# A change to a kernel

A Trainium2 kernel in Tile. Each change is traced through the code before it is run; then its result is given, and at the end why.

## The inputs

From the reference program:

~~~python
kernel_name = 'mk_conv_seq_d2_conv_nchw512_ba0c9a'
def setup_inputs(seed: int = 0):
    np.random.seed(seed)
    _w = jnp.asarray
    def _rec_inputs():
        import jax
        import jax.numpy as jnp
        _gk = jax.random.key(seed)
        x = -0.0003929 + 0.9999 * jax.random.normal(jax.random.fold_in(_gk, 1), (8, 512, 64, 64), jnp.float32)
        return x
    x = _rec_inputs()
    def _L0_conv_setup():
        import jax, jax.numpy as jnp
        import numpy as np
        B, C, H, W = (8, 512, 64, 64)
        K = 8
        def conv1x1(x, w, b):
            return jnp.einsum('bchw,oc->bohw', x, w) + b[None, :, None, None]
        def maxpool2x2(x):
            b, c, h, w = x.shape
            return x.reshape(b, c, h // 2, 2, w // 2, 2).max(axis=(3, 5))
        key = jax.random.key(seed)
        ks = jax.random.split(key, 9)
        Cqk, Cv = (C // K, C // 2)
        sc = lambda fan_in: 1.0 / np.sqrt(fan_in)
        return {'x': jax.random.normal(ks[0], (B, C, H, W), jnp.float32), 'Wf': jax.random.normal(ks[1], (Cqk, C), jnp.float32) * sc(C), 'bf': jnp.zeros((Cqk,), jnp.float32), 'Wg': jax.random.normal(ks[2], (Cqk, C), jnp.float32) * sc(C), 'bg': jnp.zeros((Cqk,), jnp.float32), 'Wh': jax.random.normal(ks[3], (Cv, C), jnp.float32) * sc(C), 'bh': jnp.zeros((Cv,), jnp.float32), 'Wv': jax.random.normal(ks[4], (C, Cv), jnp.float32) * sc(Cv), 'bv': jnp.zeros((C,), jnp.float32), 'gamma': jnp.float32(0.5)}
    _L0_conv_all = _L0_conv_setup()
    _L0_conv_in = {k: v for k, v in _L0_conv_all.items() if k in ('Wf', 'bf', 'Wg', 'bg', 'Wh', 'bh', 'Wv', 'bv', 'gamma', )}
    del _L0_conv_all
    def _L1_conv_setup():
        import jax, jax.numpy as jnp
        import numpy as np
        PARAM = 10.0
        EPS = 1e-10
        def delu(x):
            return PARAM * jax.nn.relu(x) + jnp.exp(PARAM * jnp.minimum(x, 0.0))
        key = jax.random.key(seed)
        ks = jax.random.split(key, 8)
        B, C, H, W = (8, 512, 64, 64)
        d = C // 8
        x = jax.random.normal(ks[0], (B, C, H, W), dtype=jnp.float32)
        wq = jax.random.normal(ks[1], (d, C), dtype=jnp.float32) * 0.02
        bq = jnp.zeros((d,), dtype=jnp.float32)
        wk = jax.random.normal(ks[2], (d, C), dtype=jnp.float32) * 0.02
        bk = jnp.zeros((d,), dtype=jnp.float32)
        wv = jax.random.normal(ks[3], (C, C), dtype=jnp.float32) * 0.02
        bv = jnp.zeros((C,), dtype=jnp.float32)
        gamma = jnp.zeros((1,), dtype=jnp.float32) + 0.5
        return {'x': x, 'wq': wq, 'bq': bq, 'wk': wk, 'bk': bk, 'wv': wv, 'bv': bv, 'gamma': gamma}
    _L1_conv_all = _L1_conv_setup()
    _L1_conv_in = {k: v for k, v in _L1_conv_all.items() if k in ('wq', 'bq', 'wk', 'bk', 'wv', 'bv', 'gamma', )}
    del _L1_conv_all
    return {
        "x": x,
        "L0_conv_Wf": _L0_conv_in["Wf"],
        "L0_conv_bf": _L0_conv_in["bf"],
        "L0_conv_Wg": _L0_conv_in["Wg"],
        "L0_conv_bg": _L0_conv_in["bg"],
        "L0_conv_Wh": _L0_conv_in["Wh"],
        "L0_conv_bh": _L0_conv_in["bh"],
        "L0_conv_Wv": _L0_conv_in["Wv"],
        "L0_conv_bv": _L0_conv_in["bv"],
        "L0_conv_gamma": _L0_conv_in["gamma"],
        "L1_conv_wq": _L1_conv_in["wq"],
        "L1_conv_bq": _L1_conv_in["bq"],
        "L1_conv_wk": _L1_conv_in["wk"],
        "L1_conv_bk": _L1_conv_in["bk"],
        "L1_conv_wv": _L1_conv_in["wv"],
        "L1_conv_bv": _L1_conv_in["bv"],
        "L1_conv_gamma": _L1_conv_in["gamma"],
    }
~~~

## The kernel

This version passes the check below. Parts that the changes do not touch are left out, as marked.

~~~python
from contextlib import ExitStack
import concourse.bass as bass
import concourse.tile as tile
from concourse import mybir
from concourse._compat import with_exitstack
from concourse.masks import make_identity
F32 = mybir.dt.float32
AF = mybir.ActivationFunctionType
ALU = mybir.AluOpType
AX = mybir.AxisListType
PARAM = 10.0
EPS = 1e-10
P = 128
QP = 32
CH = 512
# ... lines 16 to 38 left out
):
    nc = tc.nc
    B, C, H, W = x.shape
    N = H * W
    D = WfT.shape[1]
    CV = WhT.shape[1]
    KT = C // P
    VT = CV // P
    NCHUNK = N // CH
    M = N // 4
    MT = M // P
    NT = CH // P
    TOTAL = B * NCHUNK
    HN = CH // 2
# ... lines 53 to 55 left out
    const = ctx.enter_context(tc.tile_pool(name="const", bufs=1))
    w_p = const.tile([P, 20, P], F32, name="w_p")
    b_fg = const.tile([P, 1], F32, name="b_fg")
    b_h = const.tile([P, VT], F32, name="b_h")
    w_v = const.tile([P, VT, C], F32, name="w_v")
# ... lines 61 to 72 left out
    kk = const.tile([P, CH], F32, name="kk")
# ... lines 74 to 77 left out
    def winograd_weights(name, a11, a12, a21, a22, shape):
        t = const.tile([P, 4] + shape, F32, name=name)
# ... lines 80 to 86 left out
    def product_weights(w_fg, w_h, spare):
# ... lines 88 to 94 left out
        nc.scalar.copy(w[18], a[0, 3])
        nc.scalar.copy(w[17], a[2, 1])
        nc.scalar.copy(w[11], a[1, 3])
# ... lines 98 to 124 left out
    def load_late():
        of_v = WvT.rearrange("(v k q i) o -> v q i k o", v=VT, k=2, q=2)
        for q in range(2):
            for v in range(VT):
                nc.sync.dma_start(out=w_v[bass.ts(2 * q + v, QP)], in_=of_v[v, q])
# ... lines 130 to 141 left out
    def prepare_late(i):
        if i == 0:
            nc.gpsimd.tensor_scalar(w_v, w_v, g0, None, ALU.mult)
        elif i < 5:
# ... lines 146 to 153 left out
    def run(ctx, general):
# ... lines 155 to 157 left out
        image = ctx.enter_context(tc.tile_pool(name="image", bufs=2))
        qpool = ctx.enter_context(tc.tile_pool(name="qpool", bufs=5))
        work1 = ctx.enter_context(tc.tile_pool(name="work1", bufs=1))
        work = ctx.enter_context(tc.tile_pool(name="work", bufs=2))
        temp = ctx.enter_context(tc.tile_pool(name="temp", bufs=7))
        turned = ctx.enter_context(tc.tile_pool(name="turned", bufs=1))
        small = ctx.enter_context(tc.tile_pool(name="small", bufs=4))
        rows = ctx.enter_context(tc.tile_pool(name="rows", bufs=2, space=bass.MemoryType.DRAM))
        spilled = ctx.enter_context(tc.tile_pool(name="spilled", bufs=12, space=bass.MemoryType.DRAM))
        psum = ctx.enter_context(tc.tile_pool(name="psum", bufs=1, space=bass.MemoryType.PSUM))
        ring = {"next": 0, "of": (0, 8), "steady": False}
        def bank(name, tag=None):
            if tag is None:
                first, n = ring["of"]
                tag = f"m{first + ring['next'] % n}"
                ring["next"] += 1
            return psum.tile([P, CH], F32, tag=tag, name=name)
        def fixed(i, late=None):
            if ring["steady"]:
                return f"m{i}"
            return None if late is None or ring["of"] == (0, 8) else f"m{late}"
        def wide(name, i):
            return bank(name, f"m{4 + i}" if ring["of"] == (0, 4) and i < 4 else None)
        def scratch(name):
            return temp.tile([P, CH], F32, tag="t", name=name)
        if not general:
            w_fg = work1.tile([P, VT, CH], F32, tag="o", name="w_fg").rearrange("p v n -> p (v n)")
            w_fg = w_fg[:, 0:CH].rearrange("p (k n) -> p k n", k=KT)
            nc.scalar.dma_start(out=w_fg[:, :, 0:D], in_=WfT.rearrange("(k p) o -> p k o", p=P))
            nc.scalar.dma_start(out=w_fg[:, :, D : 2 * D], in_=WgT.rearrange("(k p) o -> p k o", p=P))
            w_h = work1.tile([P, 2, CH], F32, tag="r", name="w_h").rearrange("p i n -> p (i n)")
            w_h = w_h.rearrange("p (k n) -> p k n", k=KT)
            nc.scalar.dma_start(out=w_h, in_=WhT.rearrange("(k p) o -> p k o", p=P))
            nc.scalar.dma_start(out=b_fg[0:D], in_=bf.rearrange("(p o) -> p o", o=1))
            nc.scalar.dma_start(out=b_fg[D : 2 * D], in_=bg.rearrange("(p o) -> p o", o=1))
            nc.scalar.dma_start(out=b_h, in_=bh.rearrange("(k p) -> p k", p=P))
# ... lines 194 to 199 stand in the diff
            if a == LEAD - 2:
                x_a[a] = xb.tile([P, KT, CH], F32, tag="xb", name=f"xa_{a}")
            elif a < LEAD - 2 and a % 3 < 2:
                if a == 0:
                    x_a["early"] = work1.tile([P, 2, KT, CH], F32, tag="E", name="x_early")
                x_a[a] = x_a["early"][:, a % 3]
            else:
                x_a[a] = xa.tile([P, KT, CH], F32, tag="xa", name=f"xa_{a}")
            if a == 0:
                for k in range(KT):
                    nc.sync.dma_start(out=x_a[a][:, k, :], in_=xr[b, :, k, bass.ts(j, CH)])
            else:
                if a == 1 and not general:
                    nc.gpsimd.tensor_copy(x_a[a][0:1, 0, 0:1], w_fg[0:1, 0, 2 * D - 1 : 2 * D])
                nc.sync.dma_start(out=x_a[a], in_=xr[b, :, :, bass.ts(j, CH)])
        def waits(s):
            return TOTAL - NCHUNK <= s < TOTAL - 1
        def load_b(s):
            b, j = divmod(s, NCHUNK)
            if waits(s - 1) and s % 2:
                x_b[s] = xa.tile([P, KT, CH], F32, tag="xa", name=f"xb_{s}")
            else:
                x_b[s] = xb.tile([P, KT, CH], F32, tag="xb", name=f"xb_{s}")
            nc.sync.dma_start(out=x_b[s], in_=xr[b, :, :, bass.ts(j, CH)])
        st = {}
# ... lines 225 to 231 stand in the diff
                src.rearrange("p (a r b c) -> p a b r c", r=2, b=W // 2, c=2),
                AX.XY, ALU.max,
            )
        def image_of(a):
            b, j = divmod(a, NCHUNK)
            if j == 0 and b not in st:
                st[b] = {
                    "g": image.tile([P, MT // 2, P], F32, tag="g", name=f"g_{b}"),
                    "vT": image.tile([P, MT, CV], F32, tag="vT", name=f"vT_{b}"),
                    "ks": image.tile([P, NCHUNK], F32, tag="ks", name=f"ks_{b}"),
                    "G": image.tile([P, C], F32, tag="G", name=f"G_{b}"),
                }
            return st[b]
# ... lines 245 to 273 left out
        def a_conv(a):
            b, j = divmod(a, NCHUNK)
            v, slots, chains, acc, todo = {}, {}, {}, {}, []
            def at(t, fn, *args):
                todo.append((t, fn, args))
            def rows_of(t):
                return t.rearrange("p (y w) -> p y w", w=W)
            def operand(name):
                if name not in v:
                    if name[0] == "b":
                        v[name] = parity(x_a[a][:, int(name[1]), :], int(name[2]))
                    else:
                        t, i = divmod(B_SLOT[name], 2)
                        if s_early and a % 2:
                            t, i = B_SLOT[name] // 4, B_SLOT[name] % 4
                            if t not in slots:
                                slots[t] = blocks(f"v{t}_{a}", f"T{t + 1}")
                        elif t not in slots:
                            slots[t] = work1.tile([P, 2, HN], F32, tag=f"B{t}", name=f"v{t}_{a}")
# ... lines 293 to 295 left out
            def sums(first, last):
                for i, (to_, x, y, op) in enumerate(B_SUMS[first:last]):
                    e = nc.vector if s_early and first == 0 else nc.gpsimd
                    e.tensor_tensor(operand(to_), operand(x), operand(y), op)
            def product(p):
                c = CHAIN[p]
                if p in HEADS:
                    tag = HEADS[p] - 4 * (s_early and a % 2)
                    chains[c] = bank(f"{c}_{a}", f"m{tag}")[:, 0:HN]
# ... lines 305 to 310 left out
            def into(to_, c, op):
                nc.vector.tensor_tensor(to_, to_, chains[c], op)
            def first_20():
                tag = "o" if s_early and a % 2 else "h"
                acc["h"] = work1.tile([P, 2, VT, HN], F32, tag=tag, name=f"h_{a}")
                nc.scalar.activation(h(2, 0), chains["A"], AF.Identity, bias=b_h[:, 1:2])
            def first_01():
                acc["fg"] = scratch(f"fg_{a}")[:, 0:HN]
                nc.scalar.copy(acc["fg"], chains["B"])
# ... lines 320 to 338 left out
            def out_f():
                f = acc["f"] = scratch(f"fs_{a}")
# ... lines 341 to 343 left out
                nc.scalar.copy(parity(f[0:D], 1), rows_of(acc["fg"][0:D]))
                spills[a] = f
            def out_pool():
                vp = vps[a] = work1.tile([P, VT, P], F32, tag="vp", name=f"vp_{a}")
                m = scratch(f"hm_{a}").rearrange("p (v n) -> p v n", v=VT)
# ... lines 349 to 371 left out
            if s_early:
                zeroth[a] = todo[0]
                first = [todo[1]] + [x for x in todo if x[1] in (first_20, first_01, first_11_21)]
                first += [x for x in todo if x[1] is product and x[2][0] in (1, 3, 8, 14, 17, 2, 4)]
                first += todo[-3:]
                todo[:] = [x for x in todo if x not in first][1:]
                firsts[a] = sorted(first, key=lambda x: x[0])
# ... lines 379 to 394 left out
        def a_direct(a):
            b, j = divmod(a, NCHUNK)
            todo, m = [], []
            def product(k):
                if k == 0:
                    m[:] = [bank(f"F{i}_{a}") for i in range(3)]
# ... lines 401 to 403 left out
            def evict():
                f = spills[a] = scratch(f"fs_{a}")
                nc.scalar.activation(f, m[0], AF.Identity, bias=b_fg)
                h = m_sb["h"] = scratch(f"h0_{a}").rearrange("p (v n) -> p v n", v=VT)
                for v in range(VT):
# ... lines 409 to 414 left out
            def out():
                h, f = m_sb["h"], spills[a]
                for v in range(VT):
# ... lines 418 to 421 left out
                vp = vps[a] = work1.tile([P, VT, P], F32, tag="vp", name=f"vp_{a}")
                h = h.rearrange("p v (n c) -> p c v n", c=2)
                nc.vector.tensor_tensor(vp, h[:, 0], h[:, 1], ALU.max)
                up = slice(D, 2 * D)
                g = scratch(f"gr_{a}")[:, 0:HN]
                nc.vector.tensor_tensor(
                    parity_rows(g[up]), parity(f[up], 0), parity(f[up], 1), ALU.max
                )
                g = g.rearrange("p (n c) -> p c n", c=2)
                nc.vector.tensor_tensor(
                    image_of(a)["g"][half(j % 2), j // 2, :], g[up, 0], g[up, 1], ALU.max
                )
            for k in range(KT):
                todo.append((17.9 + 0.1 * k, product, (k,)))
# ... lines 436 to 445 stand in the diff
        def load_f(n):
            f = work1.tile([P, CH], F32, tag="f", name=f"f_{n}")
            for e in range(2):
                nc.sync.dma_start(out=f[half(e)], in_=fs[n])
            fs[n] = f
        def flip_v(a):
            u = flipped["v", a] = work1.tile([P, NT, CV // NT], F32, tag="vf", name=f"vf_{a}")
            nc.vector.transpose(
                u.rearrange("p q (v i) -> p v q i", v=VT), vps[a].rearrange("p v (q i) -> p v q i", q=NT)
# ... lines 455 to 462 stand in the diff
            for v in range(VT):
                nc.tensor.transpose(vT[:, bass.ts(v, P)], vps[a][:, v, :], ident)
            nc.scalar.copy(
                st[b]["vT"][:, j, :].rearrange("p (q v i) -> p v q i", q=NT, v=VT),
                vT[:, 0:CV].rearrange("p (v q i) -> p v q i", v=VT, q=NT),
            )
        def sums_of_v(b):
            hm = MT // 2
            a11, a12, a21, a22 = (
                st[b]["vT"][:, bass.ts(j, hm), bass.ts(i, P)] for i in range(2) for j in range(2)
            )
            s1, s2, s3, s4 = (
                work1.tile([P, hm, P], F32, tag=f"S{i}", name=f"S{i}_{b}") for i in range(1, 5)
# ... lines 476 to 481 left out
            st[b]["v7"] = {1: a11, 2: a12, 3: s4, 4: a22, 5: s1, 6: s2, 7: s3}
        def exponentials():
            if "E" not in late:
                late["E"] = work1.tile([P, MT, CH], F32, tag="E", name="E")
            return late["E"]
        def weigh(s, i):
            g = st[s // NCHUNK]["g"]
            sc = [wide(f"s_{s}_{i}_{e}", 2 * i + e) for e in range(2)]
# ... lines 490 to 495 left out
        def weigh_general(s, t):
            g = st[s // NCHUNK]["g"]
            sc = [bank(f"s_{s}_{t}_{e}") for e in range(2)]
# ... lines 499 to 503 left out
            for e in range(2):
                nmaxs.append(small.tile([P, 1], F32, tag="nmax", name=f"nmax_{s}_{t}_{e}"))
# ... lines 506 to 509 left out
            for e in range(2):
                p = scratch(f"p_{s}_{t}_{e}")
                nc.scalar.activation(p, sc[e], AF.Exp, bias=nmaxs[0])
                tr = bank(f"tr_{s}_{t}_{e}").rearrange("p (i n) -> p i n", n=P)
# ... lines 514 to 520 left out
        def sum_of_e(s, m):
            if m == 2:
                r = sums[s] = work1.tile([P, 2, CH], F32, tag="r", name=f"r_{s}")
                nc.vector.tensor_tensor(r, es[s][:, 0:2, :], es[s][:, 2:4, :], ALU.add)
            elif m < MT:
# ... lines 526 to 529 left out
        def by_quarters(s):
            return s < TOTAL - NCHUNK
        def total(s):
# ... lines 533 to 537 left out
            for i in range(NT):
                nc.tensor.matmul(
                    pt[bass.ts(i, QP), :], ones[:, 0:QP], sums[s][:, 0, bass.ts(i, P)],
                    start=True, stop=True,
                )
        def invert(s):
            if by_quarters(s):
                rq[s] = work1.tile([P, P], F32, tag="rq", name=f"rq_{s}")
# ... lines 546 to 548 left out
        def spread_inverses(s):
            d = rows.tile([NT, P], F32, tag="rd", name=f"rd_{s}")
            nc.sync.dma_start(out=d, in_=rq[s][0:P:QP, :])
            u = rtots[s] = work1.tile([P, CH], F32, tag="rb", name=f"rb_{s}")
            nc.sync.dma_start(out=u, in_=d.rearrange("(o i) n -> o (i n)", o=1).to_broadcast([P, CH]))
        def spread_now(s):
            rtots[s] = bank(f"rtot_{s}", "m3")
            for i in range(NT):
                row = ident[:, i * QP : i * QP + 1].to_broadcast([P, P])
                nc.tensor.matmul(
                    rtots[s][:, bass.ts(i, P)], row, rq[s], start=True, stop=True
                )
        def look(s):
            pt = totals[s]
            nc.scalar.activation(pt, pt, AF.Copy, accum_out=chk[:, 0, s : s + 1])
            nc.scalar.activation(pt, rq[s], AF.Copy, accum_out=chk[:, 1, s : s + 1])
        def block(s, i, j):
            return es[s][:, bass.ts(i, MT // 2), bass.ts(j, HN)]
        def normalize_block(s, i, j):
            b = block(s, i, j)
# ... lines 569 to 576 stand in the diff
                te[s][6] = blocks(f"T2_{s}", "T2")
                nc.vector.tensor_tensor(te[s][6], block(s, 1, 1), te[s][5], ALU.subtract)
            elif i == 3:
                te[s][7] = blocks(f"T3_{s}", "T3")
                nc.vector.tensor_tensor(te[s][7], block(s, 1, 1), block(s, 0, 1), ALU.subtract)
            else:
                te[s][4] = blocks(f"T4_{s}", "T4")
                (nc.gpsimd if ring["steady"] else nc.vector).tensor_tensor(te[s][4], te[s][6], block(s, 1, 0), ALU.subtract)
        def attend(s, at, ts):
            v7, hm, m = st[s // NCHUNK]["v7"], MT // 2, {}
            def product(i):
                more = i in (6, 7)
                if not more:
                    m[i] = bank(f"M{i}_{s}", fixed(*{1: (1,), 2: (0, 0), 3: (2, 2), 4: (1, 1), 5: (6,)}[i]))[:, 0:HN]
                a = m[{6: 2, 7: 3}.get(i, i)]
                for k in range(hm):
                    nc.tensor.matmul(
                        a, v7[i][:, k, :], te[s][i][:, k, :], start=not more and k == 0,
                        stop=k == hm - 1, skip_group_check=more,
                    )
                if i == 2:
                    m["u"] = scratch(f"m_{s}")
                    nc.scalar.copy(m["u"][:, 0:HN], m[2])
                if i == 3:
                    nc.scalar.copy(m["u"][:, HN:CH], m[3])
            def out_2():
                o = os_[s] = work1.tile([P, VT, CH], F32, tag="o", name=f"o_{s}")
# ... lines 604 to 607 left out
            def out_7():
                to[s] = blocks(f"to_{s}", "T2")
                nc.scalar.copy(to[s][:, 2], m[3])
# ... lines 611 to 624 left out
        def project(s, at, t, t_store):
# ... lines 626 to 628 left out
            def product(i):
# ... lines 630 to 635 left out
                if not more:
                    m[i] = bank(f"N{i}_{s}", fixed(*{1: (1, 1), 2: (0,), 4: (3,), 7: (2,)}[i])).rearrange("p (k n) -> p k n", k=2)
# ... lines 638 to 643 left out
            def evict(ij):
                u = scratch(f"n{ij[0]}{ij[1]}_{s}").rearrange("p (k n) -> p k n", k=2)
# ... lines 646 to 659 left out
            def store():
                b, j = divmod(s, NCHUNK)
                nc.sync.dma_start(out=outr[b, :, :, bass.ts(j, CH)], in_=x_b[s])
            last = s + LEAD >= TOTAL
            for i, n, n_last in ((1, 0, 0), (2, 1, 1), (4, 2, 2), (6, 4.4, 3), (7, 5.4, 4), (5, 7.4, 6), (3, 9.4, 9)):
                at(t + 0.86 * (n_last if last else n), product, i)
            t_evict, t_add = ((3.45, 6.05), (5.6, 6.3, 8.2, 8.6)) if last else ((4.6, 7.2), (6.2, 6.7, 8.5, 8.9))
# ... lines 667 to 676 left out
        def features(s):
# ... lines 678 to 684 left out
            pks[s] = pk
        def features_exp(s):
            e, pk = s % 2, pks[s]
            ex, r = pks[s] = scratch(f"e_{s}"), scratch(f"r_{s}")
            nc.scalar.activation(ex, pk, AF.Exp, bias=b10_kq[:, e : e + 1], scale=PARAM)
            nc.scalar.activation(r, pk, AF.Relu, bias=b10_kq[:, e : e + 1], scale=PARAM)
        def features_sum(s):
            b, j = divmod(s, NCHUNK)
            ex, r = pks[s]
            if j % 2 == 0:
                qq[s // 2] = qpool.tile([P, CH], F32, tag="qq", name=f"qq_{s // 2}")
            nc.vector.scalar_tensor_tensor(
                kk, ex, 1.0, r, ALU.min, ALU.add, accum_out=st[b]["ks"][:, j : j + 1]
            )
        def copy_q(s):
            q = half(1 - s % 2)
# ... lines 701 to 732 stand in the diff
                if t < NT // 2:
                    nc.vector.tensor_copy(xTs[s][:, t], src)
                else:
                    nc.scalar.copy(xTs[s][:, t], src)
        def turn_k(s):
            pt = bank(f"pkT_{s}").rearrange("p (t n) -> p t n", n=P)
            for t in range(NT):
                nc.tensor.transpose(pt[:, t, :], kk[:, bass.ts(t, P)], ident)
            kTs[s] = work.tile([P, NT, D], F32, tag="kT", name=f"kT_{s}")
            nc.scalar.copy(kTs[s], pt[:, :, half(s % 2)])
        def gather(s, at, t, t_out):
            b, j = divmod(s, NCHUNK)
            G, m = st[b]["G"], {}
            def product():
                pg = m["pg"] = bank(f"pg_{s}", fixed(0))
                for t in range(NT):
                    nc.tensor.matmul(
                        pg[half(t % 2), :], kTs[s][:, t, :], xTs[s][:, t],
# ... lines 751 to 759 left out
        def load_wv1(b):
            if b < B - 1:
                w = yc.tile([P, KT, C], F32, tag="y", name=f"w_v1_{b}")
            else:
                w = image.tile([P, KT, C], F32, tag="vT", name=f"w_v1_{b}")
            st[b]["w_v1"] = w
            nc.sync.dma_start(out=w, in_=wv1r)
        def start_kb(b):
            s = st[b]
# ... lines 769 to 780 left out
                )
        def turn_G_now(b, at, t):
            s = st[b]
            def product():
                pt = bank(f"pGT_{b}").rearrange("p (k d) -> p k d", d=P)[:, :, 0:D]
                for k in range(KT):
                    nc.tensor.matmul(
                        pt[:, k, :], s["G"][:, bass.ts(k, P)], two, start=True, stop=True
                    )
                gT = s["gT"] = work1.tile([P, KT, D], F32, tag="gT", name=f"gT_{b}")
                nc.scalar.mul(gT, pt, g1)
            at(t, product)
        def turn_G(b, at, ts):
# ... lines 794 to 807 stand in the diff
                g = gT.rearrange("p k (h i) -> p h k i", h=2)
                nc.vector.tensor_tensor(g, g2[:, 0], g2[:, 1], ALU.add)
                nc.vector.tensor_scalar(gT, gT, g1, None, ALU.mult)
            for t, fn in zip(ts, (flip, move, out)):
                at(t, fn)
        def make_KV(b, at, t, t_out, t_copy):
            s = st[b]
            hc = C // 2
            def product():
                pkv = s["pkv"] = bank(f"pkv_{b}")
                for k in range(KT):
                    for h in range(2):
                        nc.tensor.matmul(
# ... lines 821 to 823 left out
            def out():
                kv = s["kv"] = work1.tile([P, C], F32, tag="kv", name=f"kv_{b}")
# ... lines 826 to 832 left out
            def copy():
                kv = s["kv"]
                nc.scalar.copy(kv[half(1), 0:hc], kv[half(0), 0:hc])
            at(t, product)
            at(t_out, out)
            at(t_copy, copy)
        def normalize(pair, at, t, t_invert, t_out):
            m = {}
            def product():
                pd = m["pd"] = bank(f"pd_{pair}", fixed(3))[:, 0:P]
                for i in range(NT):
                    nc.tensor.matmul(
                        pd[bass.ts(i, QP), :], kb[:, D - QP // 2 : D + QP // 2],
                        qq[pair][:, bass.ts(i, P)], start=True, stop=True,
                    )
            def inversion():
                rd = scratch(f"rq_pd_{pair}")[:, 0:P]
                nc.vector.reciprocal(rd, m["pd"])
                d = rows.tile([2 * NT, P], F32, tag="rn", name=f"rn_{pair}_row")
                nc.sync.dma_start(out=d, in_=rd[0 : P : QP // 2, :])
                rn = m["rn"] = scratch(f"rn_{pair}")
# ... lines 854 to 859 left out
            def out():
                e = nc.gpsimd if ring["steady"] else nc.vector
                e.tensor_tensor(qq[pair], qq[pair], m["rn"], ALU.mult)
# ... lines 863 to 865 left out
        def finish(pair, ks, at, t, t_out):
            b, jp = divmod(pair, NCHUNK // 2)
            m = {}
            def product():
                kv = st[b]["kv"]
                y = m["y"] = yc.tile([P, 2, 2, CH], F32, tag="y", name=f"y_{pair}_{ks[0]}")
                for i, k in enumerate(ks):
                    for e in (1, 0):
                        pa = wide(f"pa_{pair}_{k}_{e}", 2 * k + e)
                        hf = half(1 - e)
                        nc.tensor.matmul(
                            pa, kv[hf, bass.ts(k, P)], qq[pair][hf, :], start=True, stop=True
                        )
                        nc.scalar.copy(y[:, i, e, :], pa)
# ... lines 880 to 885 left out
            if t_out is None:
# ... lines 887 to 889 left out
        def place(s, *tiles):
            b, j = divmod(s, NCHUNK)
            x_last[s] = []
            for t in tiles:
                k, n = len(x_last[s]), t.shape[1]
                nc.sync.dma_start(out=t, in_=outr[b, :, k : k + n, bass.ts(j, CH)])
                stored.setdefault(s, []).append((t, k, n))
                x_last[s] += [t[:, i, :] for i in range(n)]
        def place_first(s):
            place(s, *(
                work1.tile([P, 2, HN], F32, tag=f"B{k}", name=f"x1_{s}_{k}").rearrange(
                    "p (o i) n -> p o (i n)", o=1
# ... lines 902 to 908 stand in the diff
                    "p (o i) n -> p o (i n)", o=1
                ) for k in range(2)
            ), work1.tile([P, 2, VT, HN], F32, tag="h", name=f"x1_{s}_2").rearrange("p k v n -> p k (v n)"))
        def place_half(s, *tags):
            place(s, *(work1.tile([P, 2, CH], F32, tag=t, name=f"x1_{s}_{t}") for t in tags))
        def place_two(s):
            e = work1.tile([P, MT, CH], F32, tag="E", name=f"x1_{s}")
            place(s, e[:, 0:KT, :])
            place(s + 1, e[:, KT:MT, :])
        def divisors(pair):
            if "d" not in late:
                late["d"] = bank("d").rearrange("p (i t e) -> p i t e", t=NT, e=2)[:, 0 : NCHUNK // 2]
            for t in range(NT):
                nc.tensor.matmul(
                    late["d"][:, pair % (NCHUNK // 2), t, :], qq[pair][:, bass.ts(t, P)],
                    kb[:, 0:P:D], start=True, stop=True,
                )
        def invert_divisors(n):
            if n == 0:
                late["rd"] = small.tile([P, NCHUNK // 2, NT, 2], F32, tag="rd", name="rd")
            i = slice(2 * n, 2 * n + 2)
            nc.vector.reciprocal(late["rd"][:, i], late["d"][:, i])
        def spread(pair):
            u = scratch(f"u_{pair}")
            r = late["rd"][:, pair % (NCHUNK // 2)].rearrange("p t e -> p (t e)")
            nc.scalar.copy(
# ... lines 935 to 939 left out
        def scale(pair):
            nc.vector.tensor_tensor(qq[pair], qq[pair], late[pair], ALU.mult)
        def finish_last(pair, k):
            b, jp = divmod(pair, NCHUNK // 2)
            for e in range(2):
                pa = bank(f"pa_{pair}_{k}_{e}")
                hf = half(1 - e)
                nc.tensor.matmul(
                    pa, st[b]["kv"][hf, bass.ts(k, P)], qq[pair][hf, :], start=True, stop=True
# ... lines 949 to 952 left out
                else:
                    y = scratch(f"y_{pair}_{e}")
                    nc.scalar.copy(y, pa)
                    nc.gpsimd.tensor_tensor(x, x, y, ALU.add)
        def store_last(pair, h):
            for s in (2 * pair, 2 * pair + 1):
                b, j = divmod(s, NCHUNK)
# ... lines 960 to 962 left out
                    if k // (KT // 2) == h:
                        nc.sync.dma_start(out=outr[b, :, k : k + n, bass.ts(j, CH)], in_=t)
        def step(s):
            here, after = 0 <= s < TOTAL, 0 <= s + 1 < TOTAL
            a = s + LEAD
            b, j = divmod(s, NCHUNK)
            b_c = b - 1
            c_here = 0 <= b_c < B
            pair = (b_c * NCHUNK + j) // 2
            work = []
            ring["of"] = (0, 4) if s < 0 else (3, 5) if here else (0, 8)
            ring["steady"] = here and a < TOTAL
# ... lines 975 to 981 stand in the diff
                at(0.0, load_a, a + 2)
            if LEAD <= a + 1 < TOTAL:
                at(32.15, load_a, a + 1)
            if c_here and here and j == 0:
                at(0.6, load_wv1, b_c)
            if here:
                ts = {
                    1: (0.0, None), 2: (1.7, 4.0), 3: (3.45, None), 6: (8.8, 10.7), 7: (10.5, 12.4),
                    4: (12.2, 14.1), 5: (15.8, 17.7),
                } if a <= TOTAL else {
                    1: (0.0, None), 2: (1.7, 4.0), 3: (3.9, None), 6: (14.4, 16.1), 7: (16.2, 17.9),
                    4: (17.9, 19.7), 5: (19.6, 22.5),
                }
# ... lines 995 to 1001 stand in the diff
            if 0 <= s - 1 < TOTAL:
                late_k = waits(s - 1)
                if late_k:
                    at(21.3, features, s - 1)
                    at(24.75, features_exp, s - 1)
                    at(26.2, features_sum, s - 1)
                    at(26.25, copy_q, s - 1)
                elif here:
                    at(11.95 if a <= TOTAL else 0.1, copy_q, s - 1)
                else:
                    at(-0.5, features_exp, s - 1)
# ... lines 1013 to 1026 stand in the diff
                at(5.7 if a < TOTAL else 0.2, start_kb, b_c)
                if a < TOTAL:
                    turn_G(b_c, at, (18.65, 18.75, 38.7))
                else:
                    turn_G_now(b_c, at, 19.5)
                if a >= TOTAL:
                    make_KV(b_c, at, 21.4, 24.2, 24.2)
            if s == TOTAL - NCHUNK:
                at(8.0, late["out"])
            if c_here and here and j == 1 and a <= TOTAL:
                make_KV(b_c, at, 5.5, 5.55, 6.0)
            if c_here and here and j == 0:
                normalize(pair, at, 14.2 if a < TOTAL else 12.65, 15.95 if a < TOTAL else 13.7, 35.9 if a < TOTAL else 38.6)
            if c_here and here and j % 2 == 1 and j < NCHUNK - 1:
                normalize(pair + 1, at, 14.2 if a <= TOTAL else 12.65, 15.95 if a < TOTAL else 22.6 if a <= TOTAL else 13.7, 35.9 if a < TOTAL else 38.6)
            if c_here and here and j % 2 == 1:
# ... lines 1043 to 1046 left out
            if 0 <= a < TOTAL:
# ... lines 1048 to 1052 left out
                for t, fn, args in firsts.pop(a + 1, []) + convs.pop(a):
                    at(t, fn, *args)
                if here:
                    at(37.65, store_f, a)
                if 0 < a <= LEAD:
                    at(5.0, store_f, a - 1)
            if 0 <= s + 2 < TOTAL and s >= -1:
                at(10.0, load_f, s + 2)
            if s == -2:
                at(20.0, load_f, 0)
            if 0 <= a - 1 < TOTAL:
                early = a == NCHUNK
                if early:
                    at(29.2, a_turn, a - 1)
# ... lines 1067 to 1074 stand in the diff
                at(34.3, weigh_two, 0, 0)
                at(34.4, weigh_two, 0, 2)
            if s == -1:
                for m in (2, 4, 6, 8):
                    at(17.0, sum_of_e, 0, m)
            if after:
                n = s + 1
                if here:
                    at(5.7, weigh_two, n, 0)
                    at(7.5, weigh_two, n, 2)
                    for m, t in ((2, 9.3), (4, 10.6), (6, 11.8), (8, 13.1)):
                        at(t, sum_of_e, n, m)
                if not here:
                    t, t_invert = 23.3, 23.31
                elif s == 0:
                    t, t_invert = 20.5, 20.6
                elif a == TOTAL:
                    t, t_invert = 21.2, 22.6
                elif a > TOTAL and s % 2 == 0:
                    t, t_invert = 19.55, 19.6
                elif a > TOTAL:
                    t, t_invert = 17.95, 18.0
                else:
                    t, t_invert = 14.1, 15.9
                at(t, total, n)
                at(t_invert, invert, n)
                if n < 1:
                    at(26.3, spread_now, n)
                elif by_quarters(n):
                    at(t_invert + 0.01, spread_inverses, n)
                if not general:
                    at(19.0 if t_invert == 15.9 and a < TOTAL else 26.0 if t_invert > 22 else 21.5, look, n)
                ts = {0: (28.3, 28.29, 33.5, 33.52), 1: (29.35, 29.4, 31.7, 31.8)}
# ... lines 1108 to 1113 stand in the diff
                project(s, at, *((20.9, 31.15) if a < TOTAL else (24.8, 37.6)))
                if not waits(s):
                    at(33.0 if a < TOTAL else 35.0, features, s)
# ... lines 1117 to 1130 stand in the diff
                at(0.1, load_late)
            if not general and -7 <= s < -1:
                at(8.22, prepare_late, s + 7)
            first = TOTAL - NCHUNK
            if s == TOTAL - 4:
                at(30.0, load_wv1, B - 1)
# ... lines 1137 to 1143 stand in the diff
                at(36.9, place_half, first + 4, "T2", "T4")
            if s == TOTAL:
                pairs = [first // 2 + i for i in range(NCHUNK // 2)]
                x_last[s - 1] = [x_b[s - 1][:, k, :] for k in range(KT)]
                stored[s - 1] = [(x_b[s - 1], 0, KT)]
                at(-0.45, copy_x, s - 1)
                at(0.1, turn_k, s - 1)
                at(0.2, start_kb, B - 1)
                gather(s - 1, at, 0.25, 0.35)
                at(0.4, divisors, pairs[0])
                turn_G_now(B - 1, at, 0.5)
                at(0.6, divisors, pairs[1])
                at(0.7, invert_divisors, 0)
# ... lines 1157 to 1172 left out
            for _, _, fn, args in sorted(work, key=lambda w: w[:2]):
                fn(*args)
        if not general:
            busy = bank("busy")[:, 0:P]
            for _ in range(18):
                nc.tensor.matmul(busy, ones, ones, start=True, stop=True)
            weights = product_weights(w_fg, w_h, work1.tile([P, 2, P * 4], F32, tag="T1", name="spare").rearrange("p i n -> p (i n)").rearrange("p (i n) -> p i n", n=P))
        load_a(0)
        load_a(1)
        for a in range(2):
# ... lines 1183 to 1187 left out
            _, fn, args = zeroth[a]
            fn(*args)
        for _, fn, args in firsts.pop(0, []):
# ... lines 1191 to 1203 left out
    with tc.tile_pool(name="row", bufs=1, space=bass.MemoryType.PSUM) as last:
        row = last.tile([1, P], F32, name="row")
# ... lines 1206 to 1220 left out
def kernel(**inputs):
# ... lines 1222 to 1226 left out
    for name in _INS:
# ... lines 1228 to 1234 left out
        args.append(
            nc.dram_tensor(f"in_{name}_dram", a.shape, mybir.dt.from_np(a.dtype), kind="ExternalInput").ap()
        )
    dt = mybir.dt.from_np(_np.dtype(_OUT[1]))
    args.append(nc.dram_tensor("out_0_dram", _OUT[0], dt, kind="ExternalOutput").ap())
# ... lines 1240 to 1243 left out
~~~

## The check

Each version is built for the chip and then run in the instruction-level simulator with its race detector on. The run must end, and the outputs must be finite and agree with the reference within bounds. A version can fail by a data race, a semaphore race, a deadlock, NaN or inf, wrong values, a read of memory that it has not written, or a refusal by the build. The simulator fills memory that was never written with NaN and refuses most reads of bytes that still belong to an earlier tile. Tile gives a tile its slot at its first write; tiles of one tag take their slots in the order in which the code first writes them, while other ready work may be reordered; a deadlock over slots is found when the kernel is built.

## Change 1, to the kernel above

~~~diff
--- before.py
+++ after.py
@@ -194,6 +194,7 @@
         def blocks(name, tag):
             return work1.tile([P, 4, HN], F32, tag=tag, name=name)
         LEAD = NCHUNK + 1
+        WIDE = CH + P
         x_a, x_b = {}, {}
         def load_a(a):
             b, j = divmod(a, NCHUNK)
@@ -225,7 +226,7 @@
         fs, vps, spills = {}, {}, {}
         th, es, sums, totals, rq, rtots, te, os_, to = ({} for _ in range(9))
         pxs, x_last, stored, late = [], {}, {}, {}
-        kTs, xTs, pks, qq, flipped = ({} for _ in range(5))
+        kTs, xTs, pks, qq, flipped, moved = ({} for _ in range(6))
         def pool(dst, src):
             nc.vector.tensor_reduce(
                 dst.rearrange("p (a b) -> p a b", b=W // 2),
@@ -436,10 +437,18 @@
             todo.append((20.0, evict, ()))
             todo.append((21.0, out, ()))
             convs[a] = todo
-        def across(to_, of, first=0):
-            for q in range(to_.shape[1]):
+        def flips(s):
+            if s not in flipped:
+                flipped[s] = work1.tile([P, NT, WIDE], F32, tag="xf", name=f"xf_{s}")
+            return flipped[s]
+        def move(s, k=True):
+            u = flipped.pop(s)
+            x = moved[s] = turned.tile([P, NT, WIDE], F32, tag="xT", name=f"xT_{s}")
+            for q in range(NT):
+                n = WIDE if k and q // 2 == s % 2 else CH
                 for r in range(NT):
-                    nc.sync.dma_start(out=to_[bass.ts(r, QP), q], in_=of[bass.ts(first + q, QP), r])
+                    nc.sync.dma_start(out=x[bass.ts(r, QP), q, 0:n], in_=u[bass.ts(q, QP), r, 0:n])
+            xTs[s] = x[:, :, 0:CH].rearrange("p q (t k i) -> p t k q i", t=NT, k=KT)
         def store_f(a):
             d = fs[a] = spilled.tile([D, CH], F32, tag="f", name=f"fd_{a}")
             nc.sync.dma_start(out=d, in_=spills.pop(a)[0:D])
@@ -455,8 +464,17 @@
             )
         def move_v(a):
             b, j = divmod(a, NCHUNK)
-            v = st[b]["vT"][:, j, :].rearrange("p (q n) -> p q n", q=NT)
-            across(v, flipped.pop(("v", a)))
+            d = rows.tile([NT, P, CV // NT], F32, tag="vd", name=f"vd_{a}")
+            nc.sync.dma_start(out=d.rearrange("r p n -> p r n"), in_=flipped.pop(("v", a)))
+            moved["v", a] = d
+        def join_v(a):
+            b, j = divmod(a, NCHUNK)
+            d = moved.pop(("v", a))
+            for r in range(NT):
+                nc.sync.dma_start(
+                    out=st[b]["vT"][bass.ts(r, QP), j, :].rearrange("p (q n) -> p q n", q=NT),
+                    in_=d[r].rearrange("(q p) n -> p q n", q=NT),
+                )
         def a_turn(a):
             b, j = divmod(a, NCHUNK)
             vT = bank(f"pvT_{a}", "m2")
@@ -569,8 +587,9 @@
             r = rtots[s][:, bass.ts(j, HN)].unsqueeze(1).to_broadcast([P, MT // 2, HN])
             nc.vector.tensor_tensor(b, b, r, ALU.mult)
         def sums_of_e(s, i):
+            if s not in te:
+                te[s] = {1: block(s, 0, 0), 2: block(s, 1, 0), 3: block(s, 1, 1)}
             if i == 1:
-                te[s] = {1: block(s, 0, 0), 2: block(s, 1, 0), 3: block(s, 1, 1)}
                 te[s][5] = blocks(f"T1_{s}", "T1")
                 nc.vector.tensor_tensor(te[s][5], block(s, 0, 1), block(s, 0, 0), ALU.subtract)
             elif i == 2:
@@ -701,32 +720,28 @@
             nc.scalar.copy(qq[s // 2][q, :], kk[q, :])
         def flip_k(s):
             k = half(s % 2)
-            u = flipped["k", s] = work1.tile([P, NT, P], F32, tag="kf", name=f"kf_{s}")
             nc.vector.transpose(
-                u[k].rearrange("p q (t i) -> p t q i", t=NT), kk[k].rearrange("p (t q i) -> p t q i", t=NT, q=NT)
+                flips(s)[k, :, CH:WIDE].rearrange("p q (t i) -> p t q i", t=NT),
+                kk[k].rearrange("p (t q i) -> p t q i", t=NT, q=NT),
             )
-        def move_k(s):
+        def join_k(s):
             kT = kTs[s] = work.tile([P, NT, D], F32, tag="kT", name=f"kT_{s}")
-            u = flipped.pop(("k", s)).rearrange("p q (t i) -> p q t i", t=NT)
-            across(kT.rearrange("p t (h i) -> p h t i", h=2), u, s % 2 * 2)
+            u = moved[s][:, bass.ts(s % 2, 2), CH:WIDE]
+            nc.scalar.copy(
+                kT.rearrange("p t (h i) -> p h t i", h=2), u.rearrange("p h (t i) -> p h t i", t=NT)
+            )
         def flip_x(s, k):
-            if ("x", s) not in flipped:
-                flipped["x", s] = work1.tile([P, NT, CH], F32, tag="w", name=f"xf_{s}")
             nc.vector.transpose(
-                flipped["x", s].rearrange("p q (t k i) -> p k t q i", t=NT, k=KT)[:, k],
+                flips(s)[:, :, 0:CH].rearrange("p q (t k i) -> p k t q i", t=NT, k=KT)[:, k],
                 x_b[s][:, k, :].rearrange("p (t q i) -> p t q i", t=NT, q=NT),
             )
-        def move_x(s):
-            xT = turned.tile([P, NT, CH], F32, tag="xT", name=f"xT_{s}")
-            across(xT, flipped.pop(("x", s)))
-            xTs[s] = xT.rearrange("p q (t k i) -> p t k q i", t=NT, k=KT)
         def turn_x(s):
             pxs[:] = [bank(f"px_{s}_{t}") for t in range(NT)]
             for t in range(NT):
                 for k in range(KT):
                     nc.tensor.transpose(pxs[t][:, bass.ts(k, P)], x_b[s][:, k, bass.ts(t, P)], ident)
         def copy_x(s):
-            xT = turned.tile([P, NT, CH], F32, tag="xT", name=f"xT_{s}")
+            xT = turned.tile([P, NT, WIDE], F32, tag="xT", name=f"xT_{s}")[:, :, 0:CH]
             xTs[s] = xT.rearrange("p q (t k i) -> p t k q i", t=NT, k=KT)
             for t in range(NT):
                 src = pxs[t].rearrange("p (k q i) -> p k q i", k=KT, q=NT)
@@ -794,14 +809,16 @@
             s = st[b]
             m = {}
             def flip():
-                m["u"] = work1.tile([P, NT, P], F32, tag="kf", name=f"Gf_{b}")
+                m["u"] = scratch(f"Gf_{b}").rearrange("p (q n) -> p q n", q=NT)
                 nc.vector.transpose(
                     m["u"].rearrange("p q (k i) -> p k q i", k=KT),
                     s["G"].rearrange("p (k q i) -> p k q i", k=KT, q=NT),
                 )
             def move():
                 m["g2"] = scratch(f"g2_{b}").rearrange("p (q n) -> p q n", q=NT)
-                across(m["g2"], m["u"])
+                for q in range(NT):
+                    for r in range(NT):
+                        nc.sync.dma_start(out=m["g2"][bass.ts(r, QP), q], in_=m["u"][bass.ts(q, QP), r])
             def out():
                 gT = s["gT"] = work1.tile([P, KT, D], F32, tag="gT", name=f"gT_{b}")
                 g2 = m["g2"].rearrange("p (e h) (k i) -> p e h k i", e=2, k=KT)
@@ -902,7 +919,7 @@
                 ) for k in range(KT)
             ))
         def place_whole(s, tag):
-            place(s, work1.tile([P, KT, CH], F32, tag=tag, name=f"x1_{s}"))
+            place(s, work1.tile([P, NT, WIDE], F32, tag=tag, name=f"x1_{s}")[:, :, 0:CH])
         def place_rest(s):
             place(s, *(
                 work1.tile([P, 2, HN], F32, tag=f"B{4 + k}", name=f"x1_{s}_{k}").rearrange(
@@ -975,7 +992,7 @@
             def at(t, fn, *args):
                 work.append((t, len(work), fn, args))
             if here and s <= TOTAL - NCHUNK:
-                at(5.7 if a <= TOTAL else 0.5, load_b, s)
+                at(0.0 if a <= TOTAL else 0.5, load_b, s)
             if TOTAL - NCHUNK <= s < TOTAL - 1:
                 at(24.9, load_b, s + 1)
             if 0 <= a and a + 2 < LEAD:
@@ -995,7 +1012,8 @@
                 if s == 0:
                     ts.update({6: (4.0, 4.5), 7: (4.1, 4.6), 4: (4.2, 4.7), 5: (4.3, 4.8)})
                 attend(s, at, ts)
-                at(-0.15 if a <= TOTAL and s else -0.6, sums_of_e, s, 3)
+                if not (a <= TOTAL and s):
+                    at(-0.6, sums_of_e, s, 3)
                 at(5.6 if a <= TOTAL and s else 0.3, sums_of_e, s, 4)
                 if a <= TOTAL and s:
                     at(-0.1, sums_of_e, s, 2)
@@ -1013,14 +1031,11 @@
                     at(-0.4, features_sum, s - 1)
                     at(-0.39, copy_q, s - 1)
                 if late_k:
-                    at(26.21, flip_k, s - 1)
-                    at(26.22, move_k, s - 1)
+                    at(29.3, turn_k, s - 1)
                 elif here and a <= TOTAL:
-                    at(-0.13, flip_k, s - 1)
-                    at(-0.12, move_k, s - 1)
-                    for k in range(KT):
-                        at(5.61 + 0.01 * k, flip_x, s - 1, k)
-                    at(5.65, move_x, s - 1)
+                    at(12.0, join_k, s - 1)
+                elif here:
+                    at(3.6, join_k, s - 1)
                 if here:
                     gather(s - 1, at, *((30.9, 32.6) if late_k else (13.9, 16.0) if a <= TOTAL else (12.6, 13.5)))
             if c_here and here and j == 0:
@@ -1067,8 +1082,9 @@
                 else:
                     if ("pool", a - 1) in late:
                         at(6.9, late["pool", a - 1])
-                    at(12.0 if here else 18.5, flip_v, a - 1)
-                    at(12.1 if here else 18.7, move_v, a - 1)
+                    at(6.95 if here else 18.5, flip_v, a - 1)
+                    at(7.0 if here else 18.7, move_v, a - 1)
+                    at(22.0 if here else 20.0, join_v, a - 1)
                 if a % NCHUNK == 0:
                     at(29.25 if early else 31.3, sums_of_v, (a - 1) // NCHUNK)
             if s == -2:
@@ -1108,6 +1124,8 @@
                 for i, t in zip((1, 0, 3, 2), ts.get(n, (36.6, 24.72, 32.3, 27.0) if a < TOTAL and c_here and j % 2 else (36.6, 24.0, 32.3, 25.2) if a < TOTAL else (24.3, 26.0, 27.3, 29.2))):
                     at(t, normalize_block, n, i // 2, i % 2)
                 at(36.7 if a < TOTAL and n else 33.6, sums_of_e, n, 1)
+                if a < TOTAL and n:
+                    at(36.605, sums_of_e, n, 3)
                 if not (a < TOTAL and n):
                     at(36.0, sums_of_e, n, 2)
             if here:
@@ -1117,14 +1135,14 @@
                     if s < TOTAL - 1:
                         at(36.6 if a < TOTAL else 37.2, features_exp, s)
                         at(36.65 if a < TOTAL else 37.3, features_sum, s)
-                        if a > TOTAL - 1:
-                            at(37.4, flip_k, s)
-                            at(37.5, move_k, s)
+                        at(36.66 if a < TOTAL else 37.4, flip_k, s)
+                        at(36.67 if a < TOTAL else 37.5, move, s)
                 if s < TOTAL - 1:
+                    for k in range(KT):
+                        at((36.61 if a < TOTAL else 36.1) + 0.01 * k, flip_x, s, k)
                     if a >= TOTAL:
-                        for k in range(KT):
-                            at(36.1 + 0.01 * k, flip_x, s, k)
-                        at(36.2, move_x, s)
+                        if waits(s):
+                            at(36.2, move, s, False)
                 else:
                     at(40.4, turn_x, s)
             if not general and s == -LEAD:
@@ -1137,7 +1155,7 @@
             if s == TOTAL - 2:
                 at(37.3, place_first, first)
             if s == TOTAL - 1:
-                at(0.7, place_whole, first + 1, "w")
+                at(0.7, place_whole, first + 1, "xf")
                 at(5.0, place_rest, first + 2)
                 at(22.0, place_half, first + 3, "T1", "T3")
                 at(22.1, place_two, first + 5)
~~~

### Trace

1. The hunks in order.
- `WIDE = CH + P` = 640, and a new dict `moved`.
- `across` is replaced by `flips` (work1 tag `xf`, [128,4,640], 10240 B per partition) and `move` (turned tag `xT`, now 10240 B).
- `move_v` now goes through a DRAM tile `vd` (rows, bufs 2), with a new `join_v`.
- `sums_of_e` creates `te[s]` on whichever call comes first.
- `flip_k` and `flip_x` write into `flips(s)`. `join_k` replaces `move_k`, and `copy_x` takes a slice of a wider `xT`.
- `turn_G` uses a scratch tile for `Gf` and inline DMAs.
- `place_whole` uses tag `xf`.
- `step`: `load_b` moves to 0.0. `sums_of_e` 3 moves to 36.605 of the step before. `turn_k` serves the late steps. `join_k`, `flip_v`, `move_v`, `join_v`, `flip_x`, `flip_k` and `move` get new times.

2. Constants: N=4096, NCHUNK=8, TOTAL=64, LEAD=9, D=64, CV=256, KT=NT=4, a=s+9. So a<TOTAL means s≤54, a==TOTAL means s=55, and `waits(s)` holds for s=56..62.

3. Is the k part of `move` read only where it was written? `flip_k` writes `flips(s)[k, :, CH:WIDE]` on `half(s % 2)`, 64 partitions, for all four middle indices. `move` takes 640 columns only where `q // 2 == s % 2`. For s=0 that is q=0,1, source partitions 0..63; for s=1 it is q=2,3, partitions 64..127. The other q copy 0:512, which four `flip_x` calls fill on all partitions. `join_k` reads `moved[s][:, bass.ts(s % 2, 2), CH:WIDE]`, exactly those two q. No unwritten byte is read.

4. Does `join_k` keep the layout? The old code put `u[32(first+h)+p, r, (t i)]` at `kT[32r+p, t, (h i)]`. The new DMA gives `x[32r+p, q, 512+(t i)] = u[32q+p, r, ...]`, and the copy sends h,t,i to `p t (h i)`. Both views are [128,2,4,32]. It is an SBUF to SBUF ScalarE copy in F32, which is legal. Same values.

5. Is `flips(s)` complete before `move` pops it?
- s=0..54: `flip_x` at 36.61 to 36.64, `features_sum` 36.65, `flip_k` 36.66, `move` 36.67.
- s=55: `waits(55)` is false, so `flip_x` 36.1 to 36.13, `flip_k` 37.4, `move` 37.5; the second `move` is not entered.
- s=56..62: `flip_x`, then `move(s, False)` at 36.2, with no `flip_k`.
- s=63: `turn_x`.

Each s pops once.

6. Is `moved[s-1]` present for each `join_k`? It runs in steps 1..55 at 12.0 and in step 56 at 3.6, so for s-1=0..55. All were moved with k in the step before, and `gather` at 13.9 or 12.6 comes later. Steps 57..63 have `late_k` and call `turn_k` at 29.3, after `features_sum` at 26.2 and before `gather` at 30.9. Step 64 keeps its own `turn_k`.

7. Does `flip_x` read finished data? `x_b[s]` is also what `store` sends out, so it must be final. With a<TOTAL, `project` starts at 20.9 and its last add time is 20.9+8.9=29.8; the flip is at 36.61. With a≥TOTAL the last add is at most 24.8+8.9=33.7; the flip is at 36.1. Final in both.

8. Can `load_b` at 0.0 overwrite data still wanted? `flip_x(s-1)` used to stand at 5.61 of step s; it is now at 36.6 of step s-1, and the store is at 31.15. For s≤55 no printed read of `x_b[s-1]` is emitted after 0.0. Tile orders the load after the earlier readers of the slot in any case. At s=0 the pool's prior tile is `xa_7`, whose conv belongs to step -2. Closed.

9. Single-slot `xT` and `xf`: `xT` for s is first written at about 36.67 of step s, while `gather(s-1)` and `join_k(s-1)` stand at 13.9 and 12.0 of that step (30.9 against 36.2 when late). `xf` is freed by `move(s-1)` a step earlier. `place_whole` at 0.7 of step 63 follows `move(62)`. `copy_x` at step 64 follows `gather(62)` at 30.9 of step 63. No wait points backwards.

10. Does `sums_of_e(n,3)` see normalized blocks? It needs blocks 3 and 1. The zip order (1,0,3,2) puts block 1 at 36.6 (29.35 or less for n=1) and block 3 at 32.3 (31.7 for n=1). The call is at 36.605. `T3` of the current s is last read by product 7 at 10.5 or earlier, so the slot is free. Count of calls: n=1..55 come from steps 0..54 and are skipped in step n by `if not (a <= TOTAL and s)`; n=0 and n≥56 take -0.6. Exactly once each, and `te` is not rebuilt by call 1.

11. `vd`: `d` is [4,128,64]; its view `p r n` matches `vf` [128,4,64]. `join_v` reads `d[r]` as `(q p) n -> p q n`, so vT[32r+p,q,n]=vf[32q+p,r,n], as before. The Trainium skill's DMA page says a DMA that reads another's output needs the completion semaphore; `vd` is a pool tile, so Tile places that wait. `move_v` at 7.0 follows `flip_v` 6.95 and the pool closure at 6.9. `join_v` at 22.0 precedes `sums_of_v` at 31.3. At most one `vd` is made per step.

12. Does the DMA in `move` step partitions outside dim 0? Both sides are slices of 32 partitions with contiguous columns at a fixed q or r, so it is the legal form on the skill's DMA page.

13. PSUM: `turn_k` takes one extra ring bank in late steps, tags m3..m7. Around it, in printed code: pk 21.3, N2, N4, N7, pkT, then pg, which lands on pk's bank when nothing else intervenes, and pk is read by 24.75. Left-out `finish` calls may take more; they would wait for N banks, whose remaining products 5 and 3 need no new bank. `turn_k` itself needs only kk and `ident`. No cycle is printed. All 128 rows of `kk` are written by every `features_sum`, so the full transpose meets no stale NaN.

14. `Gf` in scratch: live from 18.65 until the moves at 18.75, in a seven-slot tag; its release needs only those DMAs, which write `g2`, itself the next scratch. That requires two free slots at that time; other live holders seen (`rn`, `fg`) leave room. The left-out lines cannot be counted fully.

15. Space: `w` 8192 plus `kf` 2048 become `xf` 10240, a zero sum as far as printed uses go. `xT` grows by 2048 B. The full total cannot be formed from the printed lines.

16. No fault is found. The riskiest new access is `join_k` on the partly written `moved[s]`; it is closed by `n = WIDE if k and q // 2 == s % 2 else CH`. Residual risks are the 2 KiB of SBUF and an unseen slot cycle. The forecast is a pass.

Verdict before the run: it passes the check (chance of passing: 82 in 100).

### Result

The version passed the check.

## Why change 1 passed

A near version read memory that it had not written, or went out of bounds:

~~~text
RuntimeError: Attempt to read data for sbuf tensor xf_55_16958 (id: 2141) accessed memory that's potentially conflicting with
  - xf_54_16745 (line 445, id: 2117)
~~~

From that version to this one (the hunks that bear on the fault; 5 others are left out):

~~~diff
--- before.py
+++ after.py
@@ -195,8 +195,5 @@
             return work1.tile([P, 4, HN], F32, tag=tag, name=name)
         LEAD = NCHUNK + 1
-        V_RUN = CV // NT
-        V_AT = CH
-        K_AT = CH + V_RUN
-        WIDE = K_AT + P
+        WIDE = CH + P
         x_a, x_b = {}, {}
         def load_a(a):
@@ -441,20 +438,16 @@
             todo.append((21.0, out, ()))
             convs[a] = todo
-        def flips(of):
-            if of not in flipped:
-                flipped[of] = work1.tile([P, NT, WIDE], F32, tag="xf", name=f"xf_{of}")
-            return flipped[of]
-        def move(of, s, a, k=True):
-            u = flipped.pop(of)
-            x = moved[of] = turned.tile([P, NT, WIDE], F32, tag="xT", name=f"xT_{of}")
+        def flips(s):
+            if s not in flipped:
+                flipped[s] = work1.tile([P, NT, WIDE], F32, tag="xf", name=f"xf_{s}")
+            return flipped[s]
+        def move(s, k=True):
+            u = flipped.pop(s)
+            x = moved[s] = turned.tile([P, NT, WIDE], F32, tag="xT", name=f"xT_{s}")
             for q in range(NT):
-                first = 0 if s is not None else CH
-                last = WIDE if k and s is not None and q // 2 == s % 2 else V_AT + V_RUN if a is not None else CH
+                n = WIDE if k and q // 2 == s % 2 else CH
                 for r in range(NT):
-                    nc.sync.dma_start(
-                        out=x[bass.ts(r, QP), q, first:last], in_=u[bass.ts(q, QP), r, first:last]
-                    )
-            if s is not None:
-                xTs[s] = x[:, :, 0:CH].rearrange("p q (t k i) -> p t k q i", t=NT, k=KT)
+                    nc.sync.dma_start(out=x[bass.ts(r, QP), q, 0:n], in_=u[bass.ts(q, QP), r, 0:n])
+            xTs[s] = x[:, :, 0:CH].rearrange("p q (t k i) -> p t k q i", t=NT, k=KT)
         def store_f(a):
             d = fs[a] = spilled.tile([D, CH], F32, tag="f", name=f"fd_{a}")
@@ -465,13 +458,22 @@
                 nc.sync.dma_start(out=f[half(e)], in_=fs[n])
             fs[n] = f
-        def flip_v(a, of):
+        def flip_v(a):
+            u = flipped["v", a] = work1.tile([P, NT, CV // NT], F32, tag="vf", name=f"vf_{a}")
             nc.vector.transpose(
-                flips(of)[:, :, V_AT:K_AT].rearrange("p q (v i) -> p v q i", v=VT),
-                vps[a].rearrange("p v (q i) -> p v q i", q=NT),
+                u.rearrange("p q (v i) -> p v q i", v=VT), vps[a].rearrange("p v (q i) -> p v q i", q=NT)
             )
-        def join_v(a, of):
+        def move_v(a):
             b, j = divmod(a, NCHUNK)
-            v = st[b]["vT"][:, j, :].rearrange("p (q n) -> p q n", q=NT)
-            nc.scalar.copy(v, moved[of][:, :, V_AT:K_AT])
+            d = rows.tile([NT, P, CV // NT], F32, tag="vd", name=f"vd_{a}")
+            nc.sync.dma_start(out=d.rearrange("r p n -> p r n"), in_=flipped.pop(("v", a)))
+            moved["v", a] = d
+        def join_v(a):
+            b, j = divmod(a, NCHUNK)
+            d = moved.pop(("v", a))
+            for r in range(NT):
+                nc.sync.dma_start(
+                    out=st[b]["vT"][bass.ts(r, QP), j, :].rearrange("p (q n) -> p q n", q=NT),
+                    in_=d[r].rearrange("(q p) n -> p q n", q=NT),
+                )
         def a_turn(a):
             b, j = divmod(a, NCHUNK)
@@ -719,10 +722,10 @@
             k = half(s % 2)
             nc.vector.transpose(
-                flips(s)[k, :, K_AT:WIDE].rearrange("p q (t i) -> p t q i", t=NT),
+                flips(s)[k, :, CH:WIDE].rearrange("p q (t i) -> p t q i", t=NT),
                 kk[k].rearrange("p (t q i) -> p t q i", t=NT, q=NT),
             )
         def join_k(s):
             kT = kTs[s] = work.tile([P, NT, D], F32, tag="kT", name=f"kT_{s}")
-            u = moved[s][:, bass.ts(s % 2, 2), K_AT:WIDE]
+            u = moved[s][:, bass.ts(s % 2, 2), CH:WIDE]
             nc.scalar.copy(
                 kT.rearrange("p t (h i) -> p h t i", h=2), u.rearrange("p h (t i) -> p h t i", t=NT)
@@ -1083,9 +1083,7 @@
                     if ("pool", a - 1) in late:
                         at(6.9, late["pool", a - 1])
-                    of = s - 1 if s > 0 else f"v{a}"
-                    at(8.0 if s > 0 else 18.5, flip_v, a - 1, of)
-                    if s <= 0:
-                        at(18.7, move, of, None, a - 1)
-                    at(13.0 if s > 0 else 28.2, join_v, a - 1, of)
+                    at(6.95 if here else 18.5, flip_v, a - 1)
+                    at(7.0 if here else 18.7, move_v, a - 1)
+                    at(22.0 if here else 20.0, join_v, a - 1)
                 if a % NCHUNK == 0:
                     at(29.25 if early else 31.3, sums_of_v, (a - 1) // NCHUNK)
@@ -1136,13 +1136,12 @@
                         at(36.6 if a < TOTAL else 37.2, features_exp, s)
                         at(36.65 if a < TOTAL else 37.3, features_sum, s)
-                        if a > TOTAL - 1:
-                            at(37.4, flip_k, s)
-                            at(37.5, move, s, s, None)
+                        at(36.66 if a < TOTAL else 37.4, flip_k, s)
+                        at(36.67 if a < TOTAL else 37.5, move, s)
                 if s < TOTAL - 1:
+                    for k in range(KT):
+                        at((36.61 if a < TOTAL else 36.1) + 0.01 * k, flip_x, s, k)
                     if a >= TOTAL:
-                        for k in range(KT):
-                            at(36.1 + 0.01 * k, flip_x, s, k)
                         if waits(s):
-                            at(36.2, move, s, s, None, False)
+                            at(36.2, move, s, False)
                 else:
                     at(40.4, turn_x, s)
~~~

The easiest place to break is the DMA in `move`. It reads one run of columns of `xf`, which separate transposes fill, and the tag has one slot, so unwritten bytes still belong to the tile before. Here the run is `n = WIDE if k and q // 2 == s % 2 else CH`. `flip_x` fills columns 0:512 on all partitions. `flip_k` fills `CH:WIDE`, 512:640, on just the half whose q take the wide run. The two writers meet at 512, so nothing is left between them.

The near version put V's 64 columns at 512:576, between x and k (`K_AT = CH + V_RUN`). For s up to 54 `flip_v` filled them. For s=55 the call was `move, s, s, None`. With q=2,3, `q // 2 == s % 2` chose `WIDE` before `a is not None` was tested, so 0:704 was read. No `flip_v` targets `xf_55`: its a-1 would be 64, past `0 <= a - 1 < TOTAL`. Columns 512:576 of partitions 64 to 127 still held `xf_54`, where `flip_v(63, 54)` wrote. The message names `xf_55` and `xf_54`; it does not name the reader, but the DMA in `move` is the only printed read of an `xf` tile that `flips` makes. The deciding rule, that a DMA may not read a tile where an earlier tile's bytes remain, is the simulator's, as the message shows.

The trace in hindsight. The forecast was right. Step 3 decided it: it matched the 640-column run with the half and the columns that `flip_k` writes. Step 5 added that s=55 reaches `flip_k` before its only `move`. Step 7's 33.7 adds the 8.9 of the other tuple, where with `last` true the sum is 24.8+8.6=33.4, and its bound still holds. The times, slots, shapes and the 10240, 8192 and 2048 byte sums recount. Steps 7, 13, 14 and 15 rested partly on left-out lines: the add times, `finish`, the scratch holders and the SBUF total. The pass settles that the build finds space and no slot cycle, and that no read of stale bytes is met in the simulator; it settles nothing about a chip, which was not run.

To carry over. When several transposes fill column ranges of one staging tile and one DMA moves a run of it, check for every trip, above all the last of each phase, that each column in the run has a writer in that trip, gaps between ranges included.
